# A change to a kernel

A Trainium2 kernel in Tile. Each change is traced through the code before it is run; then its result is given, and at the end why.

## The inputs

From the reference program:

~~~python
kernel_name = 'mk_macaron_d2_jaxref_r8_d865b0'
~~~

The reference program's inputs, by name, type and shape:

~~~text
L0_attn_x: float32 [8, 256, 128]
L0_attn_Wq: float32 [128, 128]
L0_attn_Wk: float32 [128, 128]
L0_attn_Wv: float32 [128, 128]
L0_attn_Wo: float32 [128, 128]
L0_attn_Wbeta: float32 [16, 128]
L0_attn_rms_weight: float32 [128]
L0_ffn_gate_w: float32 [8, 128]
L0_ffn_gate_b: float32 [8]
L0_ffn_w1: float32 [8, 128, 512]
L0_ffn_b1: float32 [8, 512]
L0_ffn_w2: float32 [8, 512, 128]
L0_ffn_b2: float32 [8, 128]
L1_attn_w_qkv: float32 [128, 384]
L1_attn_w_out: float32 [128, 128]
L1_attn_b_out: float32 [128]
L1_attn_gamma: float32 [128]
L1_attn_beta: float32 [128]
L1_ffn_Wg: float32 [128, 8]
L1_ffn_W1: float32 [8, 128, 256]
L1_ffn_W2: float32 [8, 256, 128]
~~~

## The kernel

This version passes the check below. Parts that the changes do not touch are left out, as marked.

~~~python
from contextlib import ExitStack
import concourse.bass as bass
import concourse.tile as tile
from concourse.ap import dram_disjoint_views
from concourse import mybir
from concourse.masks import make_identity
from concourse._compat import with_exitstack
F32 = mybir.dt.float32
I32 = mybir.dt.int32
BF16 = mybir.dt.bfloat16
AF = mybir.ActivationFunctionType
ALU = mybir.AluOpType
AX = mybir.AxisListType
# ... lines 14 to 19 stand in the diff
SL = P // B
NT = S // SL
TB = 4
NB = NT // TB
BW = TB * P
CT = TB * SL
F0, F1 = 512, 256
CHUNKS = [(0, 3), (3, 4), (7, 4), (11, 3), (14, 2)]
BANKS = {"h": 3, "y": 2, "m": 2, "f": 1, "gates": 1}
CAP = B * S // E
SORTED = NT // 2
EPS = 1e-5
QSCALE = 1.0 / HD**0.5
LAGS = {"pe": 0.5, "act": 0.3, "dve": 0.2, "pool": 0.2, "sp": 2.5}
class Weave:
    def __init__(self, load):
        self.table, self.load = None, load
        self.free = dict.fromkeys(("pe", "act", "dve", "pool", "sp"), 0.0)
        self.done = {}
        self.now = 0.0
        self.streams, self.at, self.nexts, self.ranks, self.rank = [], [], [], [], 0
    def also(self, engine, us, lag=0.2):
        self.free[engine] = max(self.now, self.free[engine]) + us
        return self.free[engine] + lag
    def mark(self, key, us=None):
        self.done[key] = self.now if us is None else us
    def spawn(self, stream, rank=None):
        self.ranks.append(self.rank if rank is None else rank)
        self.streams.append(stream)
        self.at.append(self.now)
        self.nexts.append(next(stream, None))
    def run(self, streams):
        for rank, s in streams:
            self.spawn(s, rank)
        streams, at, nexts = self.streams, self.at, self.nexts
        while any(n is not None for n in nexts):
            best = None
            for i, n in enumerate(nexts):
                if n is None:
                    continue
                if n[0] in self.free:
                    start = max(at[i], self.free[n[0]])
                elif n[0] == "until":
                    start = max(at[i], n[1])
                elif n in self.done:
                    start = max(at[i], self.done[n])
                else:
                    continue
                if best is None or (start, -self.ranks[i], at[i]) < best[:3]:
                    best = start, -self.ranks[i], at[i], i
# ... lines 70 to 83 left out
            at[i] = self.now = start
            nexts[i] = next(streams[i], None)
@with_exitstack
def kernel_body(ctx: ExitStack, tc: tile.TileContext, a: dict, out: bass.AP):
    nc = tc.nc
    act, dve, pe, pool = nc.scalar, nc.vector, nc.tensor, nc.gpsimd
    const = ctx.enter_context(tc.tile_pool(name="const", bufs=1))
    work = ctx.enter_context(tc.tile_pool(name="work", bufs=2))
    small = ctx.enter_context(tc.tile_pool(name="small", bufs=3))
    psum = {}
    x = const.tile([P, NT, D], F32, name="x")
# ... lines 95 to 103 left out
    ident = const.tile([P, P], F32, name="ident")
    make_identity(nc, ident)
# ... lines 106 to 112 left out
    for e in range(E):
        pool.memset(rev[:, e : e + 1], float(E - e))
    earlier = const.tile([P, P], F32, name="earlier")
    pool.affine_select(
        out=earlier, in_=ones, compare_op=ALU.is_gt, fill=0.0, base=0, pattern=[[1, P]],
        channel_multiplier=-1,
    )
    row = const.tile([P, 4], I32, name="row")
    pool.iota(row, pattern=[[0, 4]], base=0, channel_multiplier=1)
    col = const.tile([P, 4], I32, name="col")
    pool.iota(col, pattern=[[1, 4]], base=0, channel_multiplier=0)
    part = const.tile([P, 4], F32, name="part")
    x1 = const.tile([P, NT, D], F32, name="x1")
# ... lines 126 to 133 left out
    def slots_of(n, k=2):
        return (k * n * P + E * (P - 1)) // P
# ... lines 136 to 141 left out
    def woven(dram, moe, pools):
        scan_room = pools.enter_context(ExitStack())
        scan = scan_room.enter_context(tc.tile_pool(name="scan", bufs=2))
        weave = Weave(act.preload_act_table_set)
        also, mark = weave.also, weave.mark
# ... lines 147 to 150 left out
        def vec(n):
            return "dve", 0.07 + 0.00105 * n, 0.14
        tile_no = const.tile([P, slots_of(NT)], F32, name="tile_no")
        pool.iota(
            tile_no, pattern=[[1, slots_of(NT)]], base=0, channel_multiplier=0,
            allow_small_or_imprecise_dtypes=True,
        )
        before = const.tile([E, 2, E], F32, name="before")
        pool.memset(before, 1.0)
        pool.affine_select(
            out=before[:, 1, :], in_=before[:, 1, :], compare_op=ALU.is_ge, fill=0.0, base=0,
            pattern=[[1, E]], channel_multiplier=-1,
# ... lines 163 to 178 left out
        for sign, base in ((1, 0), (-1, HD - 1)):
            pool.affine_select(
                out=heads_of, in_=heads_of, compare_op=ALU.is_ge, fill=0.0, base=base,
                pattern=[[-sign * HD, NH]], channel_multiplier=sign,
# ... lines 183 to 187 left out
        pool.affine_select(
            out=sooner, in_=sooner, compare_op=ALU.is_gt, fill=0.0, base=0, pattern=[[1, E], [-1, E]],
            channel_multiplier=0,
# ... lines 191 to 205 left out
        sorted_tiles = {key: slots_of(sizes[key]) for key in calls if key in is_sorted}
# ... lines 207 to 221 left out
        def statistics(src, n, name, tag, bufs=1):
# ... lines 223 to 234 left out
        def layer_norm(dst, src, n, name, tag, bufs=1):
# ... lines 236 to 244 left out
        most = max(n for _, n in calls.values())
        def flat(shape, n, name, tag, dt, bufs, nt=None):
# ... lines 247 to 303 left out
        def transposed(src, m, name, tag):
            b = yield from acquire("m")
            yield "pe", 0.15 * m
            pt = bank("m", b, [P, TB, P], f"pt{name}")
# ... lines 308 to 314 left out
        def gates(key):
            t0, n = calls[key]
            name = "g" + "".join(map(str, key))
            xs = x[:, t0 : t0 + n]
            c = chosen[key] = {}
            def own(shape, tag, dt=F32):
                return flat(shape, n, f"{tag}{name}", tag, dt, 1)
            def kept(shape, tag):
# ... lines 323 to 354 left out
            for g in range(0, n, TB):
                m = min(TB, n - g)
                big = [
                    moe.tile([P, TB, E, E], F32, name=f"big{name}_{g}_{k}", tag=f"big{k}", bufs=1)[:, :m]
# ... lines 359 to 399 left out
        def turned_gates(key, g, m):
# ... lines 401 to 407 left out
            for i in range(m):
                pe.transpose(pg[:, i, :], gate[:, g + i, :], ident)
# ... lines 410 to 414 left out
        def biasing(key):
# ... lines 416 to 423 left out
            xs = x[:, t0 : t0 + m, :]
            yield vec(m * D)
            dve.tensor_tensor(xs, xs, pb[:, :m], ALU.add)
            mark(("free", "m", b))
            mark(("biased", key))
        def route(key, then=None):
            c = chosen[key]
            n = sizes[key]
            K = c["o"].shape[1]
            name = "r" + "".join(map(str, key))
            nt = slots_of(n, K)
            both = c["both"]
            def own(shape, tag, dt=F32):
                return flat(shape, n, f"{tag}{name}", tag, dt, 1, nt)
            def kept(shape, tag, dt=I32):
                return flat(shape, n, f"{tag}{name}", f"{tag}k", dt, 2, nt)
            b = yield from acquire("m")
            yield "pe", 0.15 * n
            pc = bank("m", b, [P, most + 2, E], f"pc{name}")
            counts = pc[:E, most, 0:1]
            for i in range(n):
                pe.matmul(counts, lhsT=both[:, i, :], rhs=ones[:, 0:1], start=i == 0, stop=i == n - 1)
            over = moe.tile([E, most], F32, name=f"over{name}", tag="over", bufs=1)[:, :n]
            yield vec(n)
            dve.scalar_tensor_tensor(
                over, tile_no[:E, :n], float(P), counts.to_broadcast([E, n]), ALU.mult, ALU.is_lt
            )
            tiles = moe.tile([E, 1], F32, name=f"tiles{name}", tag="tiles", bufs=1)
            yield vec(n)
            dve.tensor_reduce(tiles, over, AX.X, ALU.add)
            tb = moe.tile([E, P], F32, name=f"tb{name}", tag="tb", bufs=1)
            yield vec(P)
            dve.tensor_scalar(tb, ones[:E, :], tiles, None, ALU.mult)
            yield "pe", 0.2 * n + 0.2
            end = pc[:, most + 1, :]
# ... lines 459 to 467 left out
            sel = moe.tile([P, 2, most, E], F32, name=f"sel{name}", tag="sel", bufs=1)[:, :K, :n, :]
            yield vec(K * n * E)
            dve.tensor_tensor(
                sel, place.unsqueeze(1).to_broadcast([P, K, n, E]), c["o"], ALU.mult
            )
            slot = kept([P, 2 * n], "slot")[:, : K * n]
            yield vec(K * n * E)
            with nc.allow_low_precision("whole numbers below 4096"):
                dve.tensor_reduce(slot.rearrange("p (k n) -> p k n", k=K), sel, AX.X, ALU.add)
            past = own([P, nt, E], "past")
            yield vec(nt * E)
            dve.tensor_tensor(
                past, tile_no[:, :nt].unsqueeze(2).to_broadcast([P, nt, E]), bc_mid(end, nt), ALU.is_ge
            )
            mark(("free", "m", b))
            te = own([P, nt], "te")
            yield vec(nt * E)
            dve.tensor_reduce(te, past, AX.X, ALU.add)
            tei = kept([P, nt], "tei")
            yield vec(nt)
            dve.tensor_scalar(tei, te, float(E - 1), None, ALU.min)
            slots = [slot[:, k * n : (k + 1) * n] for k in range(K)]
            c.update(slots=slots, te=tei)
            mark(("expert", key))
            weave.spawn(scattering(key, slots))
            if then:
                yield from then
        def scattering(key, slots):
            c = chosen[key]
            n = sizes[key]
# ... lines 498 to 527 stand in the diff
        WB = 8
        W2 = moe.tile([P, E, F0], F32, name="W2", tag="W2", bufs=1)
        loaded = []
        released = [0]
        taken = [0]
        users = []
        def experts_of(key, t, engine):
            m = min(TB, sorted_tiles[key] - t)
            _, values = nc.values_load_multi_w_load_instructions(
                chosen[key]["te"][0:1, t : t + m], engines=[engine], min_val=0, max_val=E - 1,
# ... lines 538 to 540 left out
        def loading():
            for key in [*calls, *("f0", "f1")]:
                sort = key in sorted_tiles
                if sort:
                    yield "expert", key
                for t in range(sorted_tiles[key] if sort else E):
                    k = len(loaded)
                    if key in calls or t % 2 == 0:
# ... lines 549 to 551 left out
                        room = moe.tile([P, F0 + n_f], F32, name=f"w{k}", tag="w", bufs=WB)
                    users[-1] = k
                    yield "sp", 0.9 if sort and t % TB == 0 else 0.4, 0
                    w = room
                    if sort:
                        if t % TB == 0:
                            es = experts_of(key, t, mybir.EngineType.SP)
                        if key in calls:
                            src = a["w0"][bass.ds(es[t % TB], 1)]
                        else:
                            src = a["w1"][bass.ds(es[t % TB], 1), :, :F1]
# ... lines 563 to 567 left out
                    mark(("weights", k), weave.now + 3.0)
                    if key == ("in", 0):
                        yield "sp", 0.4, 0
                        sync.dma_start(out=W2[:, t, :], in_=a["w02"][t])
                        mark(("second", t), weave.now + 3.0)
# ... lines 573 to 581 left out
        def second(e, f):
            if isinstance(e, int):
                return W2[:, e, f * D : (f + 1) * D]
            return W2[:, bass.ds(e, 1), f * D : (f + 1) * D].rearrange("p e d -> p (e d)")
        def second1(e, f):
# ... lines 587 to 589 left out
            return l1["W"][:, bass.ds(e, 1), cols].rearrange("p e d -> p (e d)")
# ... lines 591 to 608 left out
        def dense(key):
# ... lines 610 to 614 left out
            for e in range(E + 1):
# ... lines 616 to 618 left out
                if before:
                    if key == ("in", 0):
                        yield "second", e - 1
                    yb = yield from acquire("y")
                    py = bank("y", yb, [P, TB, D], f"py{name}_{e}")
                for f in range(n_f):
                    mine = range(f * n // n_f, (f + 1) * n // n_f) if before else ()
                    if e < E:
                        k = yield from acquire("h")
                    if mine:
                        yield "free", "h", before[2]
                    yield "pe", (e < E) * 0.22 * n + 0.9 * len(mine), 0.05
                    if e < E:
# ... lines 632 to 636 left out
                        weave.spawn(emptying(k, 0.2 + 0.13 * n, relu))
                        hs.append(h)
                    for i in mine:
                        for g in range(n_f):
                            pe.matmul(
                                py[:, i, :], lhsT=before[0][g][:, i * P : (i + 1) * P],
                                rhs=second(e - 1, g), start=g == 0, stop=g == n_f - 1,
                            )
                if before:
                    release()
                    products[key, e - 1] = py, yb
                    mark(("product", key, e - 1), weave.now + 0.3)
                before = hs, w, k
            mark(("through", key))
        def adding(key):
# ... lines 652 to 654 left out
            for e in range(E):
                yield "product", key, e
                py, k = products.pop((key, e))
                for i in range(n):
                    yield "dve", 0.28, 0.0
                    xs = x[:, t0 + i, :]
                    dve.scalar_tensor_tensor(xs, py[:, i, :], gate[:, i, e : e + 1], xs, ALU.mult, ALU.add)
                mark(("free", "y", k))
            yield "biased", key
            mark(("x", key))
        sources, turn_no = {}, []
        XB = 3
        def fetching():
            k = 0
            for key, nt in sorted_tiles.items():
                yield "routed", key
                for t in range(0, nt, TB):
                    if k >= XB:
# ... lines 673 to 682 stand in the diff
                    k += 1
        def experts(key):
            name, nt = "p" + "".join(map(str, key)), sorted_tiles[key]
            n_f = (F0 if key in calls else F1) // P
            us = 0.22 * n_f
            ys = dram_of[key][1]
            pending = None
            turned = {}
            def turn(g):
                if g * TB < nt:
                    yield "fetched", key, g
                    k = yield from acquire("h")
                    yield "pe", 0.6, 0.05
# ... lines 696 to 704 stand in the diff
            def store(k, y, py, t, m):
                yield "act", 0.6
                act.copy(y[:, :m], py[:, :m])
                mark(("free", "y", k))
                yield "sp", 0.4, 3.5
                t0 = t - m + 1
                sync.dma_start(
                    out=ys[t0 * P : (t + 1) * P].rearrange("(q p) d -> p q d", p=P), in_=y[:, :m]
# ... lines 713 to 718 stand in the diff
                if t % TB == 0:
                    yb = yield from acquire("y")
                    sums[t // TB] = yb, bank("y", yb, [P, TB, D], f"py{name}_{t}")
                yb, py = sums[t // TB]
                yield "free", "h", k
                yield "pe", us, 0.05
                for g in range(n_f):
                    pe.matmul(
# ... lines 727 to 733 stand in the diff
            yield from turn(0)
            for t in range(nt):
                if t % TB == 2:
                    yield from turn(t // TB + 1)
                if t % TB == 0:
                    es = experts_of(key, t, mybir.EngineType.PE)
                w = yield from take()
                k = yield from acquire("h")
                xT, source = turned[t // TB]
# ... lines 743 to 753 left out
                if key in calls:
                    weave.spawn(emptying(k, 1.15, relu))
                else:
                    weave.spawn(emptying(k, 0.4, gelu, GELU))
# ... lines 758 to 761 left out
        YG = 10
        BY_VECTOR = ("in", 1), ("out", n_c - 3), ("out", n_c - 2)
        def combining(key, parts):
# ... lines 765 to 769 left out
            def joined(what, g, m):
# ... lines 771 to 775 left out
                xs = x[:, t0 + g : t0 + g + m, :]
                if key in BY_VECTOR:
# ... lines 778 to 782 left out
                    dve.tensor_tensor(xs, xs, pb[:, :m], ALU.add)
                    mark(("free", "m", b))
                    for j in range(2 * g, 2 * (g + m)):
                        i, k = divmod(j, 2)
                        yield "got", key, j
                        yield "dve", 0.3, 0.0
                        dve.scalar_tensor_tensor(
                            x[:, t0 + i, :], got.pop(j), c["p"][k][:, i : i + 1], x[:, t0 + i, :], ALU.mult,
                            ALU.add,
# ... lines 792 to 795 left out
                for i in range(m):
                    gates = moe.tile([P, 2, P], F32, name=f"dg{name}_{g}_{i}", tag="dg")
                    for k in range(2):
                        yield "act", 0.28
                        act.activation(
                            gates[:, k, :], ident, AF.Copy, scale=c["p"][k][:, g + i : g + i + 1]
# ... lines 802 to 805 left out
                    for k in range(2):
                        j = 2 * (g + i) + k
                        pe.matmul(
                            pb[:, i, :], lhsT=gates[:, k, :], rhs=got.pop(j), start=False,
# ... lines 810 to 814 left out
                dve.tensor_tensor(xs, xs, pb[:, :m], ALU.add)
                mark(("free", "m", b))
                mark(("x", what))
            def back():
                for part in parts:
                    yield from joined(*part)
            weave.spawn(back())
            for j in range(2 * n):
                if j >= YG:
                    yield "back", key, j - YG
                yield "pool", 1.27, 0
                y = moe.tile([P, D], F32, name=f"yg{name}_{j}", tag="yg", bufs=YG)
                i, k = divmod(j, 2)
                pool.indirect_dma_start(
                    out=y, out_offset=None, in_=dram_of[key][1],
                    in_offset=bass.IndirectOffsetOnAxis(ap=c["slots"][k][:, i : i + 1], axis=0),
# ... lines 831 to 840 left out
        def prepare(c):
# ... lines 842 to 844 left out
            xn = work.tile([P, TB, D], F32, name=f"xn{name}", tag="xn0", bufs=1)
            xs = x[:, t0 : t0 + n]
# ... lines 847 to 857 left out
            pt = bank("m", b, [P, TB, P], f"pt{name}")
# ... lines 859 to 867 left out
            def relayout(i, pp, m, f, free, t):
# ... lines 869 to 873 left out
                sp = scan.tile([m, BW], F32, name=f"sp{name}_{i}", tag=f"sp{i % 2 if i < 3 else i}", bufs=1)
                flat_sp = sp[:, :w]
                sp = flat_sp.rearrange("m (b t) -> m b t", b=B)
# ... lines 877 to 1077 left out
        def finish(c):
# ... lines 1079 to 1128 left out
            for i in range(n):
                yield "dve", 0.28, 0.0
                xs = x[:, t0 + i, :]
                dve.scalar_tensor_tensor(xs, pw[:, i, :], ri[:, i : i + 1], xs, ALU.mult, ALU.add)
            mark(("finished", c))
        def routing():
            for key in calls:
                if key == ("in", 1):
                    weave.spawn(centring(0, gwT))
# ... lines 1138 to 1144 left out
        def tensor():
            for key in calls:
                yield from experts(key) if key in is_sorted else dense(key)
# ... lines 1148 to 1151 left out
        def combines():
            for key in calls:
# ... lines 1154 to 1157 left out
                elif key in is_sorted:
                    yield from combining(key, [(key, 0, calls[key][1])])
        def moving():
            yield "until", 200.0
            yield "sp", 0.4, 5.0
            sync.dma_start(out=rows1, in_=a["rows1"])
            for c, (t0, n) in enumerate(CHUNKS):
                yield "x", ("out", c)
                for b in range(B):
                    yield "sp", 0.4, 0
# ... lines 1168 to 1171 left out
                for half in range(2):
                    if not t0 < (half + 1) * NT // 2 <= t0 + n:
                        continue
                    yield "sp", 0.4, 2.5
                    sync.dma_start(
                        out=x1.rearrange("p (b q) d -> p q b d", q=2)[:, half],
                        in_=xd[:, half * P : (half + 1) * P, :].rearrange("b s d -> s b d"),
                    )
                    mark(("x1", half), weave.now + 2.5)
        l1 = {}
        def opening():
# ... lines 1183 to 1187 left out
            for e in range(E):
                yield "sp", 0.4, 1.0
# ... lines 1190 to 1195 left out
            bits = one([P, 10, 7], "bits", dt=I32)
# ... lines 1197 to 1203 left out
        def one(shape, name, tag=None, bufs=1, dt=F32):
            return l1["room"].tile(shape, dt, name=name, tag=tag or name, bufs=bufs)
        GROUPS = {
            "f0": [[2 * b + q for b in range(b0, b0 + TB)] for q in range(2) for b0 in (0, TB)],
            "f1": [list(range(i, i + TB)) for i in range(0, NT, TB)],
        }
        FEW = {"f0": (1, 3), "f1": (2, 3)}
        ALL = {"f0": (0, 2), "f1": (0, 1)}
        def few_of(key):
            return [t for k in FEW[key] for t in GROUPS[key][k]]
        def tiles_of(t, g):
            return t[:, g[0] : g[-1] + 1 : g[1] - g[0]]
        def heads(key):
# ... lines 1217 to 1230 stand in the diff
                yield "x1", k // 2
            else:
                yield "attended", g[0] // 2
                yield "attended", g[-1] // 2
            dense_too = k in ALL[key]
            src = tiles_of(x1, g)
            name = f"{key}{k}"
            if dense_too:
                xn = moe.tile([P, TB * D], F32, name=f"xn{name}", tag=f"xn{TB}", bufs=1)
                xn = xn.rearrange("p (n d) -> p n d", d=D)
                m = ALL[key].index(k)
                yield "through", (unsorted[-2:] if key == "f0" else [("f0", 0), ("f0", 2)])[m]
                yield from head_norm(xn, src, c, k, name)
                xT = c["xT"][k] = yield from transposed(xn, TB, name, "xTFalse")
# ... lines 1245 to 1247 left out
            else:
                m = FEW[key].index(k) * TB
                weave.spawn(head_norm(c["xn"][:, m : m + TB], src, c, k, name))
# ... lines 1251 to 1255 left out
                dve.tensor_tensor(tiles_of(c["lg"], g), pl, bc(c["rs", k], E), ALU.mult)
            mark(("free", "m", b))
            mark(("head", key, k))
        def head_norm(xn, src, c, k, name):
            mv = small.tile([P, TB, 2], F32, name=f"mv{name}", tag="mv4h")
            for i in range(TB):
                st = small.tile([P, 6], F32, name=f"st{name}_{i}", tag="st", bufs=4)
# ... lines 1263 to 1268 left out
            for i in range(TB):
                yield vec(D)
                dve.tensor_scalar(
                    xn[:, i, :], src[:, i, :], mv[:, i, 0:1], rs[:, i : i + 1], ALU.subtract, ALU.mult
                )
            mark(("xn", name))
        def choosing(key):
            c = chosen[key]
            after = dict(took="ex", sc="sd", fe="may", fr="ex")
            def own(shape, tag, dt=F32):
                return one(shape, f"{tag}{key}", f"c{after.get(tag, tag)}", dt=dt)
            yield ("masks",)
            p = yield from softmax(c["lg"], NT, own)
            bits, all_ones = l1["bits"], l1["ones"]
            thr = small.tile([P, E], F32, name=f"thr{key}", tag="thr")
            yield vec(E)
            dve.memset(thr, 0.0)
            half = NT // 2
            def many(t, k):
                return t.unsqueeze(2).to_broadcast([P, k, half, E])
            for rnd in range(10):
                cand = small.tile([P, 7, E], F32, name=f"cand{key}_{rnd}", tag="cand")
                yield vec(7 * E)
                dve.tensor_tensor(
                    cand.bitcast(I32), bc(bits[:, rnd], E), bc_mid(thr.bitcast(I32), 7), ALU.bitwise_or
# ... lines 1294 to 1297 left out
                ge = ge[:, : 7 * NT * E].rearrange("p (k n e) -> p k n e", k=7, n=NT)
                def sums(h, pc=pc, ge=ge, rnd=rnd):
                    yield "pe", 0.3, 0.25
                    for t in range(h * half, (h + 1) * half):
                        pe.matmul(pc, lhsT=all_ones, rhs=ge[:, :, t], start=t == 0, stop=t == NT - 1)
                    mark(("counted", key, rnd, h))
                for h in range(2):
                    tiles = slice(h * half, (h + 1) * half)
                    yield "dve", 0.54, 0.0
                    dve.tensor_tensor(
                        ge[:, :, tiles], p[:, tiles].unsqueeze(1).to_broadcast([P, 7, half, E]),
# ... lines 1309 to 1312 left out
                    weave.spawn(sums(h))
                ok = small.tile([P, 8, E], F32, name=f"ok{key}_{rnd}", tag="ok")
# ... lines 1315 to 1318 left out
                dve.scalar_tensor_tensor(ok[:, :7], pc, CAP - 0.5, cand, ALU.is_ge, ALU.mult)
                mark(("free", "m", b))
                thr = small.tile([P, E], F32, name=f"thr{key}_{rnd}", tag="thr")
                yield vec(8 * E)
                dve.tensor_reduce(thr, ok.rearrange("p k e -> p e k"), AX.X, ALU.max)
            gt, eq = (own([P, NT, E], tag, BF16) for tag in ("gt", "eq"))
            for t, op in ((eq, ALU.is_equal), (gt, ALU.is_gt)):
                yield vec(P)
                dve.tensor_tensor(t, p, bc_mid(thr, NT), op)
            b = yield from acquire("m")
            yield "pe", 2.6, 0.25
            pk = bank("m", b, [P, NT, E], f"pk{key}")
            for t in range(NT):
                pe.matmul(pk, lhsT=all_ones, rhs=bc_mid(gt[:, t], NT), start=t == 0, stop=False)
            for t in range(1, NT):
                pe.matmul(
                    pk[:, t:], lhsT=all_ones, rhs=eq[:, : NT - t], start=False, stop=False,
# ... lines 1336 to 1338 left out
            took = own([P, NT, E], "took")
            yield vec(P)
            dve.scalar_tensor_tensor(took, pk, CAP - 0.5, eq, ALU.is_lt, ALU.mult)
            mark(("free", "m", b))
            yield vec(P)
            dve.tensor_tensor(took, took, gt, ALU.add)
            any_ = own([P, NT], "any")
            yield vec(P)
            dve.tensor_reduce(any_, took, AX.X, ALU.max)
            free = own([P, NT], "free")
            yield vec(NT)
            dve.tensor_scalar(free, any_, -1.0, 1.0, ALU.mult, ALU.add)
            may = own([P, NT, E], "may")
            yield vec(P)
            dve.tensor_tensor(may, took, bc(free, E), ALU.max)
            pm = own([P, NT, E], "pm")
            yield vec(P)
            dve.tensor_tensor(pm, may, p, ALU.mult)
            sc = own([P, NT, E], "sc")
            yield vec(P)
            dve.scalar_tensor_tensor(sc, may, 1.0, pm, ALU.subtract, ALU.add)
            oh = own([P, NT, E], "oh")
            yield from first_largest(sc, NT, own([P, NT], "fm"), oh, own)
            o = own([P, SORTED, E], "few")
            for m in range(2):
                yield vec(TB * E)
                dve.tensor_copy(
                    o[:, m * TB : (m + 1) * TB, :], tiles_of(oh, GROUPS[key][FEW[key][m]])
                )
            c.update(both=o, o=o.unsqueeze(1))
            for k in FEW[key]:
                yield "xn", f"{key}{k}"
            mark(("normalized", key))
            yield from route(key)
            gate = own([P, NT, E], "gate")
            yield vec(P)
# ... lines 1375 to 1381 stand in the diff
                    mine[:, m * TB : (m + 1) * TB], tiles_of(gate, GROUPS[key][FEW[key][m]]), AX.X, ALU.add
                )
            c["mine"] = mine
            mark(("mine", key))
        def everyone(key):
            n_f = F1 // P
            before = None
            yield ("through", unsorted[-1]) if key == "f0" else ("weights of", 4 * B - 1)
            c = chosen[key]
            order = [(k, e) for k in ALL[key] for e in range(E)]
            for n, (k, e) in enumerate(order + [(None, None)]):
                hs = []
                if e == 0:
                    yield "head", key, k
                if before:
                    yb = yield from acquire("y")
                    py = bank("y", yb, [P, TB, D], f"py{key}_{n}")
                for f in range(n_f):
                    if k is not None:
                        hb = yield from acquire("h")
                        yield "pe", 1.0, 0.2
                        ph = bank("h", hb, [P, BW], f"ph{key}_{n}_{f}")
                        pe.matmul(
                            ph, lhsT=l1["W"][:, e, f * P : (f + 1) * P], rhs=c["xT"][k], start=True,
                            stop=True,
                        )
                        h = hidden(f"h{key}_{n}_{f}")
                        def gelu(h=h, ph=ph):
                            act.activation(h, ph, AF.Gelu)
                        weave.spawn(emptying(hb, 0.6, gelu, GELU))
                        hs.append((h, hb))
                    if before:
                        for i in range(f * TB // n_f, (f + 1) * TB // n_f):
                            for b in before[1]:
                                yield "free", "h", b
                            yield "pe", 0.5, 0.2
                            for ff in range(n_f):
                                pe.matmul(
                                    py[:, i, :], lhsT=before[0][ff][:, i * P : (i + 1) * P],
                                    rhs=second1(before[3], ff), start=ff == 0, stop=ff == n_f - 1,
                                )
                if before:
                    weave.spawn(settling(key, py, yb, before[2], before[3], n), 3 if ("gate", key) in weave.done else None)
                if e == E - 1:
                    mark(("through", (key, k)))
                before = [h for h, _ in hs], [b for _, b in hs], k, e
        SHARED = 12
        added = {}
        kept = dict.fromkeys(("f0", "f1"), 0)
        def settling(key, py, yb, k, e, n):
            c = chosen[key]
            src = py
            waits = ("gate", key) not in weave.done
            if waits:
                i = kept[key]
                kept[key] += 1
                if key == "f1" and i >= E:
                    yield "weighed", 4 * B - 1
# ... lines 1440 to 1444 left out
                act.copy(src, py)
                mark(("free", "y", yb))
            yield "gate", key
            for i, t in enumerate(GROUPS[key][k]):
                yield "dve", 0.28, 0.0
                dve.scalar_tensor_tensor(
                    x1[:, t, :], src[:, i, :], c["gate"][:, t, e : e + 1], x1[:, t, :], ALU.mult, ALU.add
                )
            if not waits:
                mark(("free", "y", yb))
# ... lines 1455 to 1458 left out
        def returning(key):
            yield "computed", key
            yield "mine", key
            c = chosen[key]
            tiles = few_of(key)
            got = {}
            def back():
                for j, t in enumerate(tiles):
                    yield "got", key, j
                    yield "dve", 0.35, 0.0
                    dve.scalar_tensor_tensor(
                        x1[:, t, :], got.pop(j), c["mine"][:, j : j + 1], x1[:, t, :], ALU.mult, ALU.add
                    )
                    mark(("moved", key, t))
            weave.spawn(back())
            for j in range(len(tiles)):
                yield "pool", 1.27, 0
                y = moe.tile([P, D], F32, name=f"yg{key}_{j}", tag="yg", bufs=YG)
                pool.indirect_dma_start(
                    out=y, out_offset=None, in_=dram_of[key][1],
                    in_offset=bass.IndirectOffsetOnAxis(ap=c["slots"][0][:, j : j + 1], axis=0),
                )
# ... lines 1481 to 1492 stand in the diff
        s_no = [0]
        made, vs, relued = {}, [], {}
        def s_bank(shape, name):
            return (yield from s_banks([(shape, name)]))[0]
        def s_banks(wanted):
            got = []
            for _ in wanted:
                tag = SCORE_BANKS[s_no[0] % len(SCORE_BANKS)]
                s_no[0] += 1
                got.append((tag, claim(tag)))
# ... lines 1503 to 1505 left out
            return [
                (bank(tag, k, shape, name), ("free", tag, k)) for (tag, k), (shape, name) in zip(got, wanted)
            ]
        def projecting():
# ... lines 1510 to 1518 left out
            for b in range(B):
                for t in (2 * b, 2 * b + 1):
                    yield "moved", "f0", t
# ... lines 1522 to 1526 left out
        def project(b):
            xn = one([P, 2, D], f"xna{b}", "xna", 2)
            yield from layer_norm(xn, x1[:, 2 * b : 2 * b + 2], 2, f"a{b}", "a")
            pt, free = yield from s_bank([P, 2, P], f"pta{b}")
            yield "pe", 0.35, 0.2
            for i in range(2):
                pe.transpose(pt[:, i, :], xn[:, i, :], ident)
            yield "act", 0.37, 0.15
            xT = one([P, S], f"xTa{b}", "xTa", 2)
            act.copy(xT, pt.rearrange("p a b -> p (a b)"))
# ... lines 1537 to 1539 left out
            pool.tensor_tensor(xb, xn, bc_mid(b_out, 2), ALU.add)
            pq, free = yield from s_bank([P, 2, S], f"pq{b}")
# ... lines 1542 to 1544 left out
            k = one([P, 4, S], f"k{b}", "k", 2)
            q = one([P, S], f"q{b}", "q", 2)
            for j in range(4):
                if j % 2:
                    yield "act", 0.4, 0.15
                    act.activation(k[:, j, :], pq[:, 1], AF.Copy, scale=part[:, j : j + 1])
                else:
                    yield vec(300)
                    dve.tensor_scalar(k[:, j, :], pq[:, 1], part[:, j : j + 1], None, ALU.mult)
# ... lines 1554 to 1569 left out
        def scoring():
            for n in range(4 * B):
                b, j = divmod(n, 4)
                if j == 0:
                    yield "projected", b
                if n == 0:
                    for t in GROUPS["f0"][ALL["f0"][1]]:
                        yield "moved", "f0", t
# ... lines 1578 to 1580 left out
                pss = yield from s_banks([([P, 2, S], f"ps{b}_{j}_{g}") for g in range(4)])
                yield "pe", 1.05, 0.2
                for kc in range(2):
                    for g in range(4):
                        rows = slice(32 * g, 32 * g + 32)
                        pe.matmul(
                            pss[g][0][:, kc, :], lhsT=k[rows, j, kc * P : (kc + 1) * P],
                            rhs=q[rows, :], start=True, stop=True,
                        )
                ws = [one([P, 2, S], f"w{b}_{j}_{g}", "w", SHARED) for g in range(4)]
                relued[n] = ws
                left = [4]
                for g in range(4):
                    weave.spawn(relu_of(n, g, *pss[g], ws[g], left))
        def relu_of(n, g, ps, free, w, left):
# ... lines 1596 to 1601 left out
            mark(free, weave.now - 0.6)
# ... lines 1603 to 1605 left out
        def weighing():
            for n in range(4 * B):
                b, j = divmod(n, 4)
                yield "weights of", n
                v = made[b][2]
                ws = relued.pop(n)
                if j == 0:
                    if b > 1:
                        yield "summed", "b", b - 2
                    sums = x[:, b % 2 * (NT // 2) : (b % 2 + 1) * (NT // 2), :].rearrange(
                        "p (j s) d -> p j (s d)", j=4
                    )
                if j % 2 == 0:
                    yb = yield from acquire("y")
                    pa = bank("y", yb, [P, 2, S], f"pa{b}_{j}")
# ... lines 1621 to 1629 left out
                if j % 2:
                    weave.spawn(summing(b, j, pa, yb, sums))
        def summing(b, j, pa, yb, sums):
            yield "act", 0.58, 0.15
            act.copy(sums[:, j - 1 : j + 1, :], pa)
            mark(("free", "y", yb))
            if j == 3:
                weave.spawn(attended(b, sums), 3)
        def attended(b, sums):
            xb = made[b][3]
            on = one([P, 2, NH, HD], f"on{b}", "on", 2)
            for qc in range(2):
                pq, free = yield from s_bank([P, 4, 4, 32], f"pqa{b}_{qc}")
                yield "pe", 0.55, 0.2
                for j in range(4):
                    pe.transpose(
                        pq[:, j].rearrange("p g i -> p (g i)"), sums[:, j, qc * P : (qc + 1) * P], ident
# ... lines 1647 to 1649 left out
                den = small.tile([P, 4, 4], F32, name=f"den{b}_{qc}", tag="den")
                yield vec(16)
                dve.tensor_scalar(den, pq[:, :, :, HD], 1e-6, None, ALU.add)
                rd = small.tile([P, 4, 4], F32, name=f"rd{b}_{qc}", tag="rd")
# ... lines 1654 to 1656 left out
                dve.tensor_tensor(
                    on[:, qc].rearrange("p (g j) d -> p j g d", j=4), pq[:, :, :, :HD], bc(rd, HD), ALU.mult
# ... lines 1659 to 1662 left out
            for qc in range(2):
                pe.transpose(po[:, qc, :], on[:, qc].rearrange("p h d -> p (h d)"), ident)
# ... lines 1665 to 1674 left out
            dve.tensor_tensor(y, pw, xb, ALU.add)
# ... lines 1676 to 1678 left out
            xs = x1[:, 2 * b : 2 * b + 2, :]
            yield "pool", 0.73
            pool.tensor_tensor(z, z, bc_mid(gamma, 2), ALU.mult)
            yield "pool", 0.73
            pool.tensor_tensor(z, z, bc_mid(beta, 2), ALU.add)
            yield "pool", 0.73
            pool.tensor_tensor(xs, xs, z, ALU.add)
            mark(("attended", b))
        weave.run(
            [
                (1, loading()), (1, fetching()), (1, routing()), (1, tensor()), (2, adds()), (2, combines()),
# ... lines 1690 to 1696 stand in the diff
    with tc.tile_pool(name="psum", bufs=2, space=PSUM) as psum["pool"], tc.tile_pool(
        name="dram", bufs=2, space=DRAM
    ) as dram, tc.tile_pool(name="moe", bufs=2) as moe, ExitStack() as pools, tc.manual_schedule(
        engines=engines
    ):
        woven(dram, moe, pools)
def _layout(inputs):
    import numpy as np
    g = {k: np.asarray(v) for k, v in inputs.items()}
    qkv = g["L1_attn_w_qkv"].reshape(D, NH, 3, HD)
    w0 = np.concatenate(
        [g["L0_ffn_w1"], g["L0_ffn_b1"].reshape(E, F0 // P, P).transpose(0, 2, 1)], axis=2
    )
    w1 = np.concatenate(
# ... lines 1711 to 1714 left out
        axis=2,
    )
    def wide(v):
        return np.broadcast_to(v, (P, v.shape[-1]))
    arrays = {
        "x": g["L0_attn_x"].reshape(B, NT, SL, D).transpose(0, 2, 1, 3).reshape(P, NT, D),
        "few": np.concatenate([g["L0_ffn_gate_w"].T, wide(g["L0_ffn_gate_b"])], axis=1),
        "w0": w0,
        "w02": g["L0_ffn_w2"].reshape(E, F0 // P, P, D).transpose(0, 2, 1, 3).reshape(E, P, F0),
        "rows0": np.concatenate(
            [g[f"L0_attn_W{k}"].T for k in "qkvo"]
            + [np.concatenate([g["L0_ffn_b2"], np.zeros((P - E, D), np.float32)])]
            + [g["L0_attn_Wbeta"].T, g["L0_attn_rms_weight"].reshape(D, 1)],
            axis=1,
        ),
        "rows1": np.concatenate(
# ... lines 1731 to 1734 left out
            axis=1,
# ... lines 1736 to 1739 left out
def kernel(**inputs):
# ... lines 1741 to 1744 left out
    for name, v in _layout(inputs).items():
        arrays[f"in_{name}_dram"] = v
        args[name] = nc.dram_tensor(
            f"in_{name}_dram", v.shape, mybir.dt.from_np(v.dtype), kind="ExternalInput"
        ).ap()
    out = nc.dram_tensor("out_0_dram", (B, S, D), F32, kind="ExternalOutput").ap()
# ... lines 1751 to 1754 left out
~~~

## The check

Each version is built for the chip and then run in the instruction-level simulator with its race detector on. The run must end, and the outputs must be finite and agree with the reference within bounds. A version can fail by a data race, a semaphore race, a deadlock, NaN or inf, wrong values, a read of memory that it has not written, or a refusal by the build. The simulator fills memory that was never written with NaN and refuses most reads of bytes that still belong to an earlier tile. Tile gives a tile its slot at its first write; tiles of one tag take their slots in the order in which the code first writes them, while other ready work may be reordered; a deadlock over slots is found when the kernel is built. The race detector takes semaphore waits and drains, with what follows from them, as order. Queue order serves between TensorE's matmuls and transposes, except in the row-tile case below; on another engine it does not order a compute instruction's write after an earlier compute instruction's read, whatever the distance. It also counts as data races, when nothing orders them, two engines on one PSUM bank and 32-partition quadrant, reads included; two matmuls from different row tiles of one tiling mode into one bank and quadrant; and two Pool instructions in which different Q7 cores both read or both write the same 16 partitions, the cores being counted from each operand's start partition. A wait on an engine's compute instruction covers its earlier compute instructions. Most reads of SBUF or PSUM bytes last written under another tensor's name are refused, padding included.

## Change 1, to the kernel above

~~~diff
--- before.py
+++ after.py
@@ -14,6 +14,7 @@
 PSUM = bass.MemoryType.PSUM
 DRAM = bass.MemoryType.DRAM
 P = 128
+DX = P + 2
 B, S, D = 8, 256, 128
 NH, HD = 16, 8
 E = 8
@@ -498,30 +499,60 @@
             yield "clear", places[key]
             yield "normalized", key
             views = dram_disjoint_views(dram_of[key][0], len(slots) * n)
+            if key == "f1":
+                yield "mine", key
+                yield ("named",)
             for i in range(n):
                 for k in range(len(slots)):
                     yield "pool", 1.3, 0
                     pool.indirect_dma_start(
                         out=views.pop(),
                         out_offset=bass.IndirectOffsetOnAxis(ap=slots[k][:, i : i + 1], axis=0),
-                        in_=c["xn"][:, i, :], in_offset=None,
+                        in_=(c["rows"] if "rows" in c else c["xn"])[:, i, :], in_offset=None,
                     )
             mark(("routed", key), weave.now + 4.0)
+            if key == "f1":
+                views = dram_disjoint_views(dram_of[key][1], n)
+                for i in range(n):
+                    yield "pool", 1.0, 0
+                    pool.indirect_dma_start(
+                        out=views.pop(),
+                        out_offset=bass.IndirectOffsetOnAxis(ap=slots[0][:, i : i + 1], axis=0),
+                        in_=x1[:, few_of(key)[i], :], in_offset=None,
+                    )
+                mark(("kept rows", key), weave.now + 3.0)
+                weave.spawn(keeping(key))
+        residuals = {}
+        delivered = dram_disjoint_views(out.rearrange("b s d -> (b s) d"), slots_of(SORTED, 1) + B)
+        def keeping(key):
+            yield "kept rows", key
+            for t in range(sorted_tiles[key]):
+                if t >= YG:
+                    yield "delivered", t - YG
+                yield "sp", 0.4, 0
+                y = moe.tile([P, D], F32, name=f"yg{key}_{t}", tag="yg", bufs=YG)
+                sync.dma_start(out=y, in_=dram_of[key][1][t * P : (t + 1) * P])
+                residuals[t] = y
+                mark(("residual", t), weave.now + 2.5)
         def dram_rows(i, nt):
-            rows = [
-                nc.dram_tensor(f"rows_{i}_{k}", [nt * P, D], F32, kind="Internal").ap() for k in range(2)
+            return [
+                nc.dram_tensor(f"rows_{i}_{k}", [nt * P, D if k or i < 3 else DX], F32, kind="Internal").ap()
+                for k in range(2)
             ]
-            return rows
         def clearing():
             for k, ((rows, _), us) in enumerate(zip(buffers, (15.0, 45.0, 300.0, 340.0))):
                 yield "until", us
-                n = rows.shape[0] // P
-                for r in range(0, n, (NT + E) // 2):
-                    m = min(n - r, (NT + E) // 2)
-                    yield "sp", 0.4, 2.0
-                    sync.dma_start(
-                        out=rows[r * P : (r + m) * P].rearrange("(p w) d -> p w d", p=P), in_=x1[:, :m, :]
-                    )
+                zeros = x1[:, : (NT + E) // 2, :].rearrange("p n d -> p (n d)")
+                for part in (rows,) if k < 3 else buffers[k]:
+                    n, w = part.shape[0] // P, part.shape[1]
+                    most_rows = zeros.shape[1] // w
+                    for r in range(0, n, most_rows):
+                        m = min(n - r, most_rows)
+                        yield "sp", 0.4, 2.0
+                        sync.dma_start(
+                            out=part[r * P : (r + m) * P].rearrange("(p w) d -> p (w d)", p=P),
+                            in_=zeros[:, : m * w],
+                        )
                 mark(("clear", k))
         buffers = [dram_rows(i, nt) for i, nt in enumerate(rooms)]
         dram_of = {key: buffers[i] for key, i in places.items()}
@@ -673,10 +704,12 @@
                         yield "turned", k - XB
                     yield "sp", 0.4, 0
                     m = min(TB, nt - t)
-                    xs = moe.tile([P, TB, D], F32, name=f"xs{k}", tag="xs", bufs=XB)
+                    rows = dram_of[key][0]
+                    w = rows.shape[1]
+                    xs = moe.tile([P, TB * DX], F32, name=f"xs{k}", tag="xs", bufs=XB)[:, : TB * w]
+                    xs = xs.rearrange("p (q d) -> p q d", d=w)
                     sync.dma_start(
-                        out=xs[:, :m],
-                        in_=dram_of[key][0][t * P : (t + m) * P].rearrange("(q p) d -> p q d", p=P),
+                        out=xs[:, :m], in_=rows[t * P : (t + m) * P].rearrange("(q p) d -> p q d", p=P)
                     )
                     sources[key, t // TB] = xs, m
                     mark(("fetched", key, t // TB), weave.now + 4.5)
@@ -696,9 +729,12 @@
                     xs, m = sources.pop((key, g))
                     pt = bank("h", k, [P, TB, P], f"pt{name}_{g}")
                     for i in range(m):
-                        pe.transpose(pt[:, i, :], xs[:, i, :], ident)
-                    mark(("turned", len(turn_no)))
+                        pe.transpose(pt[:, i, :], xs[:, i, :D], ident)
+                    if key != "f1":
+                        mark(("turned", len(turn_no)))
                     turn_no.append(g)
+                    if key == "f1":
+                        weave.spawn(targets(g, xs, m, len(turn_no) - 1), 3)
                     xT = moe.tile([P, TB, P], F32, name=f"xT{name}_{g}", tag="xsT", bufs=2)
                     weave.spawn(emptying(k, 0.6, lambda: act.copy(xT[:, :m], pt[:, :m])))
                     turned[g] = xT, k
@@ -713,6 +749,31 @@
                 )
                 if t == nt - 1:
                     mark(("computed", key))
+            targeted = {}
+            def targets(g, xs, m, n):
+                yield vec(TB)
+                at = small.tile([P, TB], I32, name=f"at{g}", tag="at", bufs=8)[:, :m]
+                dve.tensor_scalar(at, xs[:, :m, D + 1], -1.0, float(B * S), ALU.mult, ALU.add)
+                yield vec(TB)
+                by = small.tile([P, TB], F32, name=f"by{g}", tag="by", bufs=8)[:, :m]
+                dve.tensor_copy(by, xs[:, :m, D])
+                mark(("turned", n))
+                targeted[g] = at, by
+            def deliver(k, py, t):
+                g, i = divmod(t, TB)
+                yield "residual", t
+                at, by = targeted[g]
+                y = residuals.pop(t)
+                yield "dve", 0.3, 0.15
+                dve.scalar_tensor_tensor(y, py[:, i, :], by[:, i : i + 1], y, ALU.mult, ALU.add)
+                if i == TB - 1 or t == nt - 1:
+                    mark(("free", "y", k))
+                yield "pool", 1.0, 0
+                pool.indirect_dma_start(
+                    out=delivered.pop(), out_offset=bass.IndirectOffsetOnAxis(ap=at[:, i : i + 1], axis=0),
+                    in_=y, in_offset=None, bounds_check=B * S - 1, oob_is_err=False,
+                )
+                mark(("delivered", t))
             sums = {}
             of = second if key in calls else second1
             def second_of(t, e, h, k):
@@ -727,7 +788,9 @@
                         py[:, t % TB, :], lhsT=h[:, g, :], rhs=of(e, g), start=g == 0, stop=g == n_f - 1
                     )
                 release()
-                if t % TB == TB - 1 or t == nt - 1:
+                if key == "f1":
+                    weave.spawn(deliver(yb, py, t), 3)
+                elif t % TB == TB - 1 or t == nt - 1:
                     m = t % TB + 1
                     y = moe.tile([P, TB, D], F32, name=f"y{name}_{t}", tag="y")
                     weave.spawn(store(yb, y, py, t, m))
@@ -1217,14 +1280,27 @@
             yield "room", "layer1"
             c = chosen[key] = dict(xT={})
             c["lg"] = one([P, NT, E], f"lg{key}", "lg")
-            c["xn"] = moe.tile([P, most * D], F32, name=f"xn{key}", tag=f"xn{most}", bufs=1)[
-                :, : SORTED * D
-            ].rearrange("p (n d) -> p n d", d=D)
+            w = DX if key == "f1" else D
+            c["rows"] = moe.tile([P, most * D], F32, name=f"xn{key}", tag=f"xn{most}", bufs=1)[
+                :, : SORTED * w
+            ].rearrange("p (n d) -> p n d", d=w)
+            c["xn"] = c["rows"][:, :, :D]
+            if key == "f1":
+                weave.spawn(naming(c["rows"]))
             for k, g in enumerate(GROUPS[key]):
                 weave.spawn(head(key, k, g))
             for k in range(NB):
                 yield "head", key, k
             yield from choosing(key)
+        def naming(rows):
+            yield "routed", "f0"
+            tiles = few_of("f1")
+            yield "pool", 0.3
+            pool.iota(
+                rows[:, :, D + 1], pattern=[[-P, len(tiles)]], base=B * S - P * tiles[0],
+                channel_multiplier=-1, allow_small_or_imprecise_dtypes=True,
+            )
+            mark(("named",))
         def head(key, k, g):
             c = chosen[key]
             if key == "f0":
@@ -1375,7 +1451,7 @@
             dve.scalar_tensor_tensor(gate, oh, 0.5, p, ALU.mult, ALU.mult)
             c["gate"] = gate
             mark(("gate", key))
-            mine = own([P, SORTED], "mine")
+            mine = c["rows"][:, :, D] if key == "f1" else own([P, SORTED], "mine")
             for m in range(2):
                 yield vec(TB * E)
                 dve.tensor_reduce(
@@ -1481,12 +1557,13 @@
                 got[j] = y
                 mark(("got", key, j), weave.now + 3.0)
         def storing():
-            for b in range(B):
+            for b in range(few_of("f1")[0] // 2):
                 yield "moved", "f1", 2 * b
                 yield "moved", "f1", 2 * b + 1
                 yield "sp", 0.4
                 sync.dma_start(
-                    out=out[b].rearrange("(q s) d -> s q d", s=P), in_=x1[:, 2 * b : 2 * b + 2, :]
+                    out=delivered.pop(0).rearrange("(b q s) d -> b s q d", q=2, s=P)[b],
+                    in_=x1[:, 2 * b : 2 * b + 2, :],
                 )
         H1 = HD + 1
         SCORE_BANKS = ["h", "m", "h", "f", "h", "m"]
@@ -1690,7 +1767,7 @@
                 (0, scanning()), (3, preparing()), (2, constants()), (2, finishing()), (2, moving()), (1, clearing()),
                 (1, opening()), (3, heads("f0")), (-1, everyone("f0")), (1, experts("f0")), (2, returning("f0")),
                 (3, projecting()), (1, scoring()), (2, weighing()),
-                (3, heads("f1")), (-1, everyone("f1")), (1, experts("f1")), (2, returning("f1")), (1, storing()),
+                (3, heads("f1")), (-1, everyone("f1")), (1, experts("f1")), (1, storing()),
             ]
         )
     engines = {getattr(mybir.EngineType, e) for e in ("PE", "Activation", "DVE", "Pool", "SP")}
~~~

### Trace

1. Hunks in order.
 - `DX = P + 2` = 130.
 - Scattering: f1 waits on "mine" and ("named",), sends `c["rows"]`, then scatters x1 tiles into `dram_of["f1"][1]` and spawns `keeping`, which loads tag "yg".
 - `dram_rows`: buffer 3, part 0 becomes 130 wide.
 - `clearing`: flat source, and both parts for k = 3.
 - Fetching: tile "xs" becomes [P, 520] fp32.
 - `turn`: transposes `:D`; for f1, "turned" moves into `targets`.
 - `targets` and `deliver`: tags "at" and "by", bank "y", scatter to `out`.
 - `second_of`: f1 spawns `deliver` instead of `store`.
 - `heads`: `c["rows"]`, `naming` by iota.
 - `mine` for f1 is column D of the rows.
 - `storing` covers four b; `returning("f1")` is removed.

2. Sizes. `slots_of(8, 1)` = (1024 + 1016)//128 = 15 tiles. The rows tile is [P, most*D], cut to 8*130 = 1040. Does most*D reach 1040? `calls` is left out. `dense` puts n tiles into [P, TB, D], so dense calls have n <= 4, and the old cut `: SORTED * D` implies a tile at least 1024 wide. With 16 input tiles and ("in", 0) dense, ("in", 1) would be 12, giving 1536. That is consistent with the 12-tile chunks in `clearing`; it is not fully printed.

3. Clearing, k = 3: the source is 12*128 = 1536 wide. Part 0 has w = 130 and most_rows = 11; r = 0 uses m = 11 (1430 elements), r = 11 uses m = 4 (520) if the room is 15. Part 1 has w = 128: m = 12, then 3. Each `(p w) d -> p (w d)` covers m*128 rows exactly. `mark(("clear", k))` comes after both parts. For k < 3 the sizes stay as before.

4. Must the clearing bytes really be zero? Padding now selects a target: `at = -v + 2048`, and v = 0 gives 2048, which is above `bounds_check=B * S - 1`, so it is skipped. The source is x1, which `moving` later overwrites after `"x", ("out", c)`. The clear is emitted near weave time 340. Whether the first x1 load is emitted later depends on the weave's times, and the initial fill of x1 is in lines left out. This remains a risk, with no printed line showing a failure.

5. Row numbers. `few_of("f1")` takes GROUPS 2 and 3: tiles 8..15. Iota base = 2048 - 1024 = 1024, so v = 1024 - 128i - p. At i=0, p=0, v=1024 and at=1024 = 8*128. At i=3, p=5, v=635 and at=1413 = 11*128+5. At i=7, p=127, v=1 and at=2047. No real token has v = 0. `storing` uses `(b q s)`, row 256b+128q+s = 128t+p, the same numbering. All integers are exact in fp32.

6. Who writes the 130 columns before the scatter? `head_norm` writes 0..127 through `c["xn"]` (marks "xn", then "normalized"); the reduce into `mine` writes column 128, before `mark(("mine", key))`; iota writes 129, before ("named",). `scattering` yields on all three. Does waiting on "mine" close a circle? `route` only spawns `scattering` and returns; `choosing` goes on to gate and mine. No circle.

7. First write of the f1 rows tile, tag xn{most}, bufs=1. The f0 tile in that slot is last read by the f0 scatters. `naming` waits `"routed", "f0"`, marked after those are issued, so every wait points backward. The iota is on GpSimd, SBUF only, and starts at partition 0, so the cores' partitions match those of its neighbours.

8. Residual scatter. `slots[0][:, i]` follows the FEW order, as does `few_of(key)[i]`, so x1 tile 8+i goes with slot column i. x1 tiles 8..15 were final after "attended", which the f1 heads require. `settling` touches only ALL tiles, 0..7. The part 1 views are used after the clear, like part 0's.

9. `keeping`: t = 0..9 run freely and t = 10 waits `"delivered", 0`; t = 14 waits delivered 4. Tag "yg" has 10 buffers, so slot t-10 is released by an already emitted scatter. The f0 gathers end before f1 (attention waits "moved", "f0"). Does a load on SP waiting for a slot hang the weights? Its predecessor chain (scatter, DVE, PE) consists of instructions emitted earlier, so nothing waits forward.

10. Fetch and turn. Tile xs k holds rows (t+q)*128+p, and w = 130 is 520 of 520 elements; f0 cuts 512. Last f1 group: t = 12, m = 3. `targets` reads `xs[:, :m, D + 1]` and `D`, then marks `("turned", n)` with n = `len(turn_no) - 1` after the append: the same index as before. Fetch k waits turned k-3, now after the DVE reads as well. "at" and "by" have 8 buffers for 4 tiles.

11. Could `deliver` look up `targeted[g]` too early? Group 1 is turned at t = 2, its first `deliver` comes after the PE work of t = 2, 3 and 4's hidden layer and gelu. `targets` has rank 3 and needs two short DVE turns. For g = 0 the same chain of tile 0 lies between. The weave serves the earliest start, so the entry is there.

12. Bank "y": `deliver(t)` reads py[:, i] by DVE while PE goes on to py[:, i+1] in the same bank. Is that a collision? Both use one PSUM tile, and Tile orders two engines on one bank with semaphores. The `start` of the next slice clears bits, not data (the Trainium skill, "PSUM — Partial Sum Buffer"), and slice i is complete after its n_f matmuls, so its value survives.

13. Freeing "y": the mark is set by i = 3 or t = 14. Can deliver 3 overtake deliver 2? Residual marks are at least 0.4 apart, ranks equal, ties go to the smaller `at`, so the order holds.

14. Arithmetic: y = py*mine + x1, as `returning` had. Padding: by = 0, residual 0, py finite. DVE takes one PSUM input, two from SBUF, all from partition 0; `at` is int32 from whole numbers.

15. `delivered` has 15 + 8 = 23 views; 15 + 4 are popped. Stores write rows 0..1023, scatters 1024..2047 with distinct rows, so unordered writes do not meet. The Trainium skill ("DMA: Bandwidth & Descriptors") requires unique scatter indices; the repeated 2048 is dropped by the bound.

16. Removed waits: `returning("f1")` gave "moved" for tiles 8..15 and consumed "computed"; `storing` now asks only for tiles 0..7, which the ALL groups serve. No printed stream waits on the others.

17. Space: xs grows 3*32 B, "at" and "by" some 512 B per partition. Small; the total cannot be formed.

18. Weighing: no certain fault. The riskiest new access is the padding rows' use as scatter targets, closed by the zero fill and `bounds_check=B * S - 1, oob_is_err=False`, subject to x1 still being zero near 340. That access would be the first to fail if it is not. The forecast is a pass.

Verdict before the run: it passes the check (chance of passing: 75 in 100).

### Result

The version passed the check. It also gave the right result on a Trainium2 chip.

## Why change 1 passed

A near version deadlocked:

~~~text
DeadlockException: Deadlock detected!
Tile xnf0_7560 (needed by I-8086, InstTensorScalarPtr from kernel.py::1342) is waiting for a slot of tag 'xn9' of pool 'moe' (bufs=1); all of that tag's slots are held by xnf1_7563.
Tile pbout4_8116 (needed by I-8117, InstMatmult from kernel.py::423) is waiting for a slot of tag 'm1' of pool 'psum' (bufs=1); all of that tag's slots are held by plf01_8088.
If the tiles on a line above must be live at the same time, raise bufs= for their tag or give some of them another tag.
  line 1823, in kernel: with tile.TileContext(nc) as tc:
~~~

From that version to this one:

~~~diff
--- before.py
+++ after.py
@@ -502,4 +502,5 @@
             if key == "f1":
                 yield "mine", key
+                yield ("named",)
             for i in range(n):
                 for k in range(len(slots)):
@@ -1286,10 +1287,5 @@
             c["xn"] = c["rows"][:, :, :D]
             if key == "f1":
-                yield "pool", 0.3
-                pool.iota(
-                    c["rows"][:, :, D + 1], pattern=[[-P, len(few_of(key))]],
-                    base=B * S - P * few_of(key)[0], channel_multiplier=-1,
-                    allow_small_or_imprecise_dtypes=True,
-                )
+                weave.spawn(naming(c["rows"]))
             for k, g in enumerate(GROUPS[key]):
                 weave.spawn(head(key, k, g))
@@ -1297,4 +1293,13 @@
                 yield "head", key, k
             yield from choosing(key)
+        def naming(rows):
+            yield "routed", "f0"
+            tiles = few_of("f1")
+            yield "pool", 0.3
+            pool.iota(
+                rows[:, :, D + 1], pattern=[[-P, len(tiles)]], base=B * S - P * tiles[0],
+                channel_multiplier=-1, allow_small_or_imprecise_dtypes=True,
+            )
+            mark(("named",))
         def head(key, k, g):
             c = chosen[key]
~~~

The risk was the order of first writes on tag `xn{most}`, `bufs=1`, which both `xnf0` and `xnf1` use; the message calls it `xn9`. In the near version `heads("f1")` issued the iota straight after `"room", "layer1"`. The iota reads nothing, so it had no data to wait for, and it became the first write of `xnf1`. The first write of `xnf0` is the `dve.tensor_scalar` in `head_norm`, behind `"x1"`.

The message shows the result: `xnf0_7560`, needed by I-8086, waits while `xnf1_7563` holds the only slot. That slot is released only after the f1 scatters, which need f0's routing and attention first. The `pbout4_8116` line, where `plf01_8088` holds `m1`, is likely a knock-on of the stalled f0 head.

Here `naming` begins with `yield "routed", "f0"`, marked after the f0 scatters that read `c["rows"]` are issued. The other f1 writes come later still: `head_norm` behind `"attended"`, `mine` behind `choosing`. The f1 scatter waits on `("named",)`, so column `D + 1` is written before it is sent. The deciding rule, a slot given at first write and first writes in code order, comes from the check's statement. The message confirms it.

The trace in hindsight. The forecast was right. Step 7 decided it: "`naming` waits `"routed", "f0"`" is the line that keeps the slot order. Step 18 ranked the padding rows as riskier and did not name this one.

Step 2 is false where it takes "("in", 1) would be 12, giving 1536": tag `xn9` shows `most` = 9, so the tile is 9*128 = 1152 wide, and 8*130 = 1040 still fits. That step guessed at the left-out `calls`.

Step 4 left open whether x1 is still zero when cleared. Its fill is not printed; the correct results in the simulator and on the chip settle it for this input. Step 11 rested on estimated weave times; the successful build settles that the `targeted` lookup succeeded.

To carry over. When a change adds an early write without data dependencies, such as an iota, to a tile whose `bufs=1` tag an earlier phase also uses, check that it is issued after the earlier tile's first write and last reads.
